# A change to a kernel

A Trainium2 kernel in raw Bass. Each change is traced through the code before it is run; then its result is given, and at the end why.

## The inputs

The reference program's inputs, by name, type and shape:

~~~text
L0_attn_x: float32 [32, 512, 256]
L0_attn_Wq: float32 [256, 256]
L0_attn_bq: float32 [256]
L0_attn_Wk: float32 [256, 256]
L0_attn_bk: float32 [256]
L0_attn_Wv: float32 [256, 256]
L0_attn_bv: float32 [256]
L0_attn_Wo: float32 [256, 256]
L0_attn_bo: float32 [256]
L0_ffn_ln_gamma: float32 [256]
L0_ffn_ln_beta: float32 [256]
L0_ffn_fc1_q: int32 [256, 1024]
L0_ffn_fc1_scales: float32 [2, 1024]
L0_ffn_fc1_bias: float32 [1024]
L0_ffn_fc2_q: int32 [1024, 256]
L0_ffn_fc2_scales: float32 [8, 256]
L0_ffn_fc2_bias: float32 [256]
~~~

## The kernel

This version passes the check below.

~~~python
from contextlib import ExitStack
import concourse.bass as bass
from concourse import mybir
import numpy as np
F32 = mybir.dt.float32
F32R = mybir.dt.float32r
I32 = mybir.dt.int32
ALU = mybir.AluOpType
ACT = mybir.ActivationFunctionType
P = 128
EPS = 1e-5
class Event:
    def __init__(self, sem, per, step=1, early=0):
        self.sem, self.per, self.step, self.early = sem, per, step, early
    def done(self, instruction):
        return instruction.then_inc(self.sem, self.step)
    def value(self, batch, k):
        return (batch + self.early) * (self.per * self.step) + (k + 1) * self.step
class Waiter:
    def __init__(self, engine, i):
        self.engine, self.i, self.known = engine, i, {}
    def alone(self, event, shift=0, k=None):
        self.need(event, shift, k)
        self.engine.sem_inc(self.idle, 1)
    def need(self, event, shift=0, k=None):
        k = event.per - 1 if k is None else k
        if self.known.get((id(event), shift), -1) >= k:
            return
        self.known[(id(event), shift)] = k
        value = event.value(self.i + shift, k)
        if not isinstance(value, int) or value > 0:
            self.engine.wait_ge(event.sem, value)
def build(nc, x, wq_t, bq, wk_t, bk, wv_t, bv, wo_t, bo, gamma, beta, q1, sc1, b1, q2, sc2, b2, out):
    B, S, D = x.shape
    F = q1.shape[1]
    HEADS = 16
    HD = D // HEADS
    C = S // P
    T = D // P
    HT = HEADS // T
    FT = F // P
    HALF = P // 2
    U = C * T
    HV = HT // 2
    G1, G2 = sc1.shape[0], sc2.shape[0]
    SLOTS = 4
    assert D == 2 * P and S == 4 * P and HD == 16 and G1 == T and G2 == FT
    x_v = x.rearrange("b (c p) d -> b p c d", p=P)
    out_v = out.rearrange("b (c p) d -> b p c d", p=P)
    with ExitStack() as ctx:
        def sb(name, shape, dtype=F32):
            return ctx.enter_context(nc.sbuf_tensor(name, shape, dtype))
        def bank(name):
            return ctx.enter_context(nc.psum_tensor(name, [P, 512], F32))
        def sem(name):
            return ctx.enter_context(nc.semaphore(name))
        w_hi = {n: sb(f"w{n}_hi", [P, T, D], F32R) for n in "qkvo"}
        w_lo = {n: sb(f"w{n}_lo", [P, T, D], F32R) for n in "qkvo"}
        w1_q = sb("w1_q", [P, T, F], F32R)
        w2_hi, w2_lo = sb("w2_hi", [P, FT, D], F32R), sb("w2_lo", [P, FT, D], F32R)
        ident = sb("ident", [P, P])
        head_ones = sb("head_ones", [P, P])
        causal = sb("causal", [P, P])
        head_col = sb("head_col", [P, HV])
        head_one = sb("head_one", [P, HT])
        ones = sb("ones", [P, 1])
        table_warm = sb("table_warm", [P, 1])
        minus_half = sb("minus_half", [P, C])
        bias_qk = sb("bias_qk", [P, 2, T])
        bias_qkm = sb("bias_qkm", [P, 2, T])
        bias_qk1 = sb("bias_qk1", [P, 2, T])
        scale_1 = sb("scale_1", [P, T, FT])
        bias_1 = sb("bias_1", [P, FT])
        beta_w1 = sb("beta_w1", [P, T, FT])
        bias_1in = sb("bias_1in", [P, FT])
        gamma_c, beta_c, bv_c = sb("gamma_c", [P, T]), sb("beta_c", [P, T]), sb("bv_c", [P, T])
        bias_o = sb("bias_o", [P, D])
        bias_2 = sb("bias_2", [P, D])
        x_in = sb("x_in", [P, C, D])
        xb = sb("xb", [P, C, D])
        x_hat = sb("x_hat", [P, C, D])
        xt_hi, xt_lo = sb("xt_hi", [P, T, S], F32R), sb("xt_lo", [P, T, S], F32R)
        clip = sb("clip", [P, 2, S])
        phi_q, phi_k = sb("phi_q", [P, T, S]), sb("phi_k", [P, T, S])
        qk = sb("qk", [P, T, S])
        qh_hi, qh_lo = sb("qh_hi", [P, T, HV, S], F32R), sb("qh_lo", [P, T, HV, S], F32R)
        k_hi, k_lo = sb("k_hi", [P, T, S], F32R), sb("k_lo", [P, T, S], F32R)
        k_tok = sb("k_tok", [P, C, D])
        v_pad = sb("v_pad", [P, C, HT * T // 2, 4, HD])
        probs = [sb(f"probs{n}", [P, HT, P]) for n in range(2)]
        state = sb("state", [P, 2, T, P])
        gt_hi, gt_lo = sb("gt_hi", [P, T, S], F32R), sb("gt_lo", [P, T, S], F32R)
        x1 = sb("x1", [P, C, D])
        hn2 = sb("hn2", [P, C, D])
        res = sb("res", [P, C, D])
        silu_f = sb("silu_f", [P, SLOTS, S])
        s_hi, s_lo = sb("s_hi", [P, FT, S], F32R), sb("s_lo", [P, FT, S], F32R)
        stats1, stats2 = sb("stats1", [P, C, 6]), sb("stats2", [P, C, 6])
        mv1, mv2 = sb("mv1", [P, C, 2]), sb("mv2", [P, C, 2])
        ve1, rstd1 = sb("ve1", [P, C]), sb("rstd1", [P, C])
        tiny = sb("tiny", [P, 6, C])
        stage_qkvo = {n: t for n, t in zip("qkvo", (phi_q, phi_k, k_tok, x1))}
        half_w2 = [P, FT // 2, D]
        def staged(ap, shape=None):
            ap = ap.rearrange("p a n -> p (a n)")
            return ap if shape is None else ap.rearrange("p (g n) -> p g n", n=shape[-1])
        w1_i = [staged(probs[t][:, :, :]) for t in range(T)]
        w2_i = [v_pad[:, 2 * n:2 * n + 2, :, :, :].rearrange("p c r a x -> p (c r a x)").rearrange("p (g n) -> p g n", n=D)
                for n in range(2)]
        sc2_b = [staged(silu_f[:, 2 * n:2 * n + 2, :], half_w2) for n in range(2)]
        w2_f = [hn2, res]
        num = [bank(f"num{t}") for t in range(T)]
        state_acc = bank("state_acc")
        sc = [bank(f"sc{r}") for r in range(2)]
        ring = [bank(f"ring{n}") for n in range(3)]
        USES = ["v1", "ht0", "ht1", "f1a", "f1b", "den0", "f2a", "f2b", "den1", "f3a", "f3b", "f4a", "f4b",
                "f5a", "f5b", "f6a", "f6b", "f7a", "f7b", "xt0", "xt1", "k0", "q0", "z0", "z1", "wo0", "wo1"]
        NEXT_USES = {"xt0", "xt1", "k0", "q0"}
        BORROWED = {"v0": state_acc, "kt0": sc[0], "kt1": sc[1], "f0a": num[0], "f0b": num[1]}
        FFN_USES = {"ht0", "ht1", "z0", "z1"} | {f"f{j}{ab}" for j in range(FT) for ab in "ab"}
        def qk_bank(is_q, m):
            return num[is_q] if m else ring_bank("kq"[is_q] + "0")
        def ring_bank(use):
            return BORROWED[use] if use in BORROWED else ring[USES.index(use) % 3]
        def ev(name, per, **more):
            return Event(sem(name), per, **more)
        load = ev("load", 1, step=16)
        ln1_st = ev("ln1_st", 1)
        ln1_mv = ev("ln1_mv", 1)
        ln1_ve = ev("ln1_ve", 1)
        ln1_r = ev("ln1_r", 1)
        xhat = ev("xhat", 1)
        e_xb = ev("e_xb", 1)
        xt_pe, xt_h, xt_l = ev("xt_pe", T), ev("xt_h", T), ev("xt_l", T)
        qk_pe, qk_exp, qk_clip, phi = ev("qk_pe", 2 * T), ev("qk_exp", 2 * T), ev("qk_clip", 2 * T), ev("phi", 2 * T)
        v_pe, v_sb = ev("v_pe", C // 2), ev("v_sb", C)
        kt_pe, kt_sb = ev("kt_pe", C // 2), ev("kt_sb", C // 2)
        kcum, qkcum = ev("kcum", T), ev("qkcum", T)
        e_kh, e_kl, e_qh, e_ql = ev("e_kh", T), ev("e_kl", T), ev("e_qh", T), ev("e_ql", T)
        sc_pe, masked = ev("sc_pe", U), ev("masked", 2 * U)
        upd_pe, snap = ev("upd_pe", C - 1), ev("snap", C - 1)
        av_pe = ev("av_pe", U)
        den_pe, den_sb, rden = ev("den_pe", T), ev("den_sb", T), ev("rden", U)
        attn, at_h, at_l = ev("attn", T), ev("at_h", T), ev("at_l", T)
        wo_pe, e_x1 = ev("wo_pe", C // 2), ev("e_x1", C // 2)
        ln2_v = ev("ln2_v", 7)
        ln2_p = ev("ln2_p", 2)
        e_hn2 = ev("e_hn2", 1)
        F_ = dict(early=1)
        e_hn, res_a, e_res = ev("e_hn", 1, **F_), ev("res_a", 1, **F_), ev("e_res", 1, **F_)
        ht_pe, ht_h, ht_l = ev("ht_pe", T, **F_), ev("ht_h", T, **F_), ev("ht_l", T, **F_)
        f_pe = ev("f_pe", T * FT, **F_)
        f_a, f_b = ev("f_a", FT, **F_), ev("f_b", FT, **F_)
        silu, sh, sl = ev("silu", FT, **F_), ev("sh", FT, **F_), ev("sl", FT, **F_)
        z_pe, e_out = ev("z_pe", C // 2, **F_), ev("e_out", C // 2, **F_)
        store = ev("store", 2, step=16, **F_)
        Waiter.idle = sem("idle")
        p_const, p_bias, p_dma = sem("p_const"), sem("p_bias"), sem("p_dma")
        p_wdma = {n: sem(f"p_wdma_{n}") for n in ("k", "q", "v", "o", "1", "2")}
        p_split_a, p_split_v, p_v, p_pe = sem("p_split_a"), sem("p_split_v"), sem("p_v"), sem("p_pe")
        LAST_READ = {
            "v1": (v_sb, 3), "ht0": (ht_l, 0), "ht1": (ht_l, 1), "den0": (den_sb, 0),
            "den1": (den_sb, 1), "z0": (e_out, 0), "z1": (e_out, 1), "wo0": (e_x1, 0), "wo1": (e_x1, 1),
            "xt0": (xt_l, 0), "xt1": (xt_l, 1), "k0": (phi, 0), "q0": (phi, 1),
        } | {f"f{j}{ab}": ((f_a, f_b)["ab".index(ab)], j) for j in range(FT) for ab in "ab"}
        def batch_shift(use):
            return -1 if use in FFN_USES else 1 if use in NEXT_USES else 0
        def free_bank(w, use, present):
            if use == "v0":
                w.need(snap, -1)
                return
            if use in ("kt0", "kt1"):
                w.need(masked, -1)
                return
            if use in ("f0a", "f0b"):
                w.need(*((phi, 0, 3) if "v1" in present else (attn, -1)))
                return
            n = USES.index(use)
            m = n - 1
            while True:
                earlier = m < 0
                other = USES[m % len(USES)]
                shift = batch_shift(other) - earlier
                exists = other in present or (earlier and not (isinstance(w.i, int) and w.i + shift >= B))
                if USES.index(other) % 3 == USES.index(use) % 3 and exists:
                    event, k = LAST_READ[other]
                    w.need(event, shift, k)
                    return
                m -= 1
        def pe_split3(e, target, pairs):
            n = 0
            for (lh, ll), (rh, rl) in pairs:
                for a, b in ((lh, rh), (lh, rl), (ll, rh)):
                    last = e.matmul(target, a, b, start=(n == 0), stop=(n == 3 * len(pairs) - 1))
                    n += 1
            return last
        def pe_projection(e, w, n, m, s, present):
            if m:
                w.need(attn, s - 1)
            else:
                free_bank(w, n + "0", present)
            cols = slice(m * P, (m + 1) * P)
            last = pe_split3(e, qk_bank("kq".index(n), m)[:, :], [
                ((w_hi[n][:, t, cols], w_lo[n][:, t, cols]), (xt_hi[:, t, :], xt_lo[:, t, :])) for t in range(T)])
            qk_pe.done(last)
        def pe_tokens(e, w, n, lhs, use, present, event):
            free_bank(w, use, present)
            for h in range(2):
                toks = slice((2 * int(use[-1]) + h) * P, (2 * int(use[-1]) + h + 1) * P)
                last = pe_split3(e, ring_bank(use)[:, h * D:(h + 1) * D], [
                    ((lhs[0][:, t, toks], lhs[1][:, t, toks]), (w_hi[n][:, t, :], w_lo[n][:, t, :])) for t in range(T)])
            event.done(last)
        def pe_transposes(e, w, src, t, use, present, event):
            free_bank(w, use, present)
            for c in range(C):
                last = e.transpose(ring_bank(use)[:, c * P:(c + 1) * P], src[:, c, t * P:(t + 1) * P], ident[:, :])
            event.done(last)
        def pe_iteration(e, i, A, Fn, N):
            w = Waiter(e, i)
            present = {u for u in USES if (Fn if u in FFN_USES else N if u in NEXT_USES else A)}
            def x_transposes():
                w.need(xhat, 1)
                for t in range(T):
                    pe_transposes(e, w, x_hat, t, f"xt{t}", present, xt_pe)
            def ffn_in():
                w.need(e_hn2, -1)
                for t in range(T):
                    pe_transposes(e, w, hn2, t, f"ht{t}", present, ht_pe)
            def fc1(j):
                if not Fn:
                    return
                w.need(ht_l, -1)
                cols = slice(j * P, (j + 1) * P)
                for t in range(T):
                    use = f"f{j}{'ab'[t]}"
                    free_bank(w, use, present)
                    e.matmul(ring_bank(use)[:, :], w1_q[:, t, cols], gt_hi[:, t, :], start=True, stop=False)
                    f_pe.done(e.matmul(ring_bank(use)[:, :], w1_q[:, t, cols], gt_lo[:, t, :], start=False, stop=True))
            def fc2(c):
                if not Fn:
                    return
                w.need(sh, -1)
                w.need(sl, -1)
                n, h = divmod(c, 2)
                if h == 0:
                    free_bank(w, f"z{n}", present)
                toks = slice(c * P, (c + 1) * P)
                last = pe_split3(e, ring_bank(f"z{n}")[:, h * D:(h + 1) * D], [
                    ((s_hi[:, j, toks], s_lo[:, j, toks]), (w2_hi[:, j, :], w2_lo[:, j, :])) for j in range(FT)])
                if h:
                    z_pe.done(last)
            def k_transposes(n):
                w.need(phi, 0, 2)
                free_bank(w, f"kt{n}", present)
                for h in range(2):
                    for t in range(T):
                        c = 2 * n + h
                        last = e.transpose(ring_bank(f"kt{n}")[:, (h * T + t) * P:(h * T + t + 1) * P],
                                           phi_k[:, t, c * P:(c + 1) * P], ident[:, :])
                kt_pe.done(last)
            def scores(u):
                c, t = divmod(u, T)
                w.need(e_kl, 0, t)
                w.need(*((masked, 0, 2 * u - 1) if u else (kt_sb, 0)))
                toks = slice(c * P, (c + 1) * P)
                for n, (ks, qs) in enumerate(((k_hi, qh_hi), (k_lo, qh_hi), (k_hi, qh_lo))):
                    if n == 0:
                        w.need(e_qh, 0, t)
                    if n == 2:
                        w.need(e_ql, 0, t)
                    for r in range(2):
                        half = slice(r * HALF, (r + 1) * HALF)
                        last = e.matmul(sc[r][:, :], ks[half, t, toks], qs[half, t, :, toks],
                                        start=(n == 0), stop=(n == 2))
                sc_pe.done(last)
            def from_state(u):
                c, t = divmod(u, T)
                if c:
                    w.need(snap, 0, c - 1)
                    e.matmul(num[t][:, c * P:(c + 1) * P], state[:, (c - 1) % 2, t, :], phi_q[:, t, c * P:(c + 1) * P],
                             start=False, stop=False, skip_group_check=True)
            def update_state(c):
                w.need(kt_sb, 0, c // 2)
                w.need(v_sb, 0, max(c, 1))
                if c:
                    w.need(snap, 0, c - 1)
                for t in range(T):
                    last = e.matmul(state_acc[:, t * P:(t + 1) * P], k_tok[:, c, t * P:(t + 1) * P],
                                    v_pad[:, c, t * HT // 2:(t + 1) * HT // 2, 0:4:3, :],
                                    start=(c == 0 and t == 0), stop=True, skip_group_check=True)
                upd_pe.done(last)
            def values(u):
                c, t = divmod(u, T)
                w.need(masked, 0, 2 * u + 1)
                w.need(v_sb, 0, c)
                if c == 0:
                    w.need(phi, 0)
                    if Fn:
                        w.need(f_b, -1, 0)
                for odd in range(2):
                    for pair in range(HT // 2):
                        last = e.matmul(
                            num[t][32 * pair:32 * pair + 32, c * P:(c + 1) * P],
                            v_pad[:, c, t * HT // 2 + pair, 2 * odd:2 * odd + 2, :],
                            probs[u % 2][:, 2 * pair + odd, :],
                            start=(c == 0 and odd == 0), stop=(odd == 1), skip_group_check=True)
                av_pe.done(last)
            def denominator(t):
                w.need(qkcum, 0, t)
                free_bank(w, f"den{t}", present)
                den_pe.done(e.matmul(ring_bank(f"den{t}")[:, :], head_ones[:, :], qk[:, t, :], start=True, stop=True))
            def project_kq(m):
                if N:
                    w.need(xt_l, 1)
                    pe_projection(e, w, "k", m, 1, present)
                    pe_projection(e, w, "q", m, 1, present)
            def project_v(n):
                if A:
                    w.need(xt_l)
                    pe_tokens(e, w, "v", (xt_hi, xt_lo), f"v{n}", present, v_pe)
            project_v(0)
            if Fn:
                ffn_in()
            project_v(1)
            if A:
                k_transposes(0)
                k_transposes(1)
            fc1(0)
            fc1(1)
            if A:
                update_state(0)
                scores(0)
                denominator(0)
            fc1(2)
            if A:
                scores(1)
                values(0)
                denominator(1)
            for u in range(2, U):
                if u < 7:
                    fc1(u + 1)
                if A:
                    if u % T == 0 and u // T < C - 1:
                        update_state(u // T)
                    scores(u)
                if u == 6 and N:
                    x_transposes()
                if A:
                    from_state(u - 1)
                    values(u - 1)
            project_kq(0)
            fc2(0)
            if A:
                from_state(U - 1)
                values(U - 1)
            fc2(1)
            if A:
                w.need(at_l)
                for n in range(2):
                    pe_tokens(e, w, "o", (gt_hi, gt_lo), f"wo{n}", present, wo_pe)
            project_kq(1)
            fc2(2)
            fc2(3)
        def ve_norm_x(e, w, s):
            w.need(load, s)
            for c in range(C):
                last = e.bn_stats(stats1[:, c, :], x_in[:, c, :])
            ln1_st.done(last)
            w.alone(ln1_st, s)
            for c in range(C):
                last = e.bn_aggr(mv1[:, c, :], stats1[:, c, :])
            ln1_mv.done(last)
            w.need(ln1_mv, s)
            ln1_ve.done(e.tensor_scalar(ve1[:, :], mv1[:, :, 1], EPS, None, ALU.add))
        def ve_x_hat(e, w, s, c):
            w.need(ln1_r, s)
            w.need(xt_pe, s - 1)
            last = e.tensor_scalar(x_hat[:, c, :], x_in[:, c, :], mv1[:, c, 0:1], rstd1[:, c:c + 1],
                                   ALU.subtract, ALU.mult)
            if c == C - 1:
                xhat.done(last)
        def ve_lo(e, w, bank_, hi, lo, t, hi_event, shift, event):
            w.need(hi_event, shift, t)
            event.done(e.tensor_tensor(lo[:, t, :], bank_, hi[:, t, :].bitcast(F32), ALU.subtract))
        def ve_iteration(e, i, A, Fn, N, preparation=(None, None, None)):
            w = Waiter(e, i)
            def features(n, s):
                m, is_q = n // 2, n % 2
                w.need(qk_exp, s, n)
                w.need(av_pe, s - 1, U - T + m)
                dst = phi_q if is_q else phi_k
                phi.done(e.scalar_tensor_tensor(
                    out=dst[:, m, :], in0=qk_bank(is_q, m)[:, :], scalar=bias_qk1[:, 1 - is_q, m:m + 1],
                    in1=clip[:, n % 2, :], op0=ALU.add, op1=ALU.max))
            def features_(n):
                if N:
                    features(n, 1)
            def cumulate(t, s):
                w.need(phi, s, 2 * t)
                w.need(attn, s - 1)
                kcum.done(e.tensor_tensor_scan(qk[:, t, :], ones[:, 0:1].to_broadcast([P, S]), phi_k[:, t, :], 0.0,
                                               ALU.mult, ALU.add))
            def split_lo(t, s):
                w.need(sc_pe, s - 1, U - T + t)
                w.need(e_qh, s, t)
                for v in range(HV):
                    last = e.scalar_tensor_tensor(
                        out=qh_lo[:, t, v, :], in0=phi_q[:, t, :], scalar=head_col[:, v:v + 1],
                        in1=qh_hi[:, t, v, :].bitcast(F32), op0=ALU.mult, op1=ALU.subtract)
                e_ql.done(last)
            def ffn_sum(j):
                if not Fn:
                    return
                w.need(f_a, -1, j)
                w.need(f_pe, -1, T * j + 1)
                slot = silu_f[:, j % SLOTS, :]
                f_b.done(e.scalar_tensor_tensor(out=slot, in0=ring_bank(f"f{j}b")[:, :], scalar=scale_1[:, 1, j:j + 1],
                                                in1=slot, op0=ALU.mult, op1=ALU.add))
            def mask(u):
                w.need(sc_pe, 0, u)
                if u >= 2:
                    w.need(av_pe, 0, u - 2)
                else:
                    w.need(av_pe, -1)
                for r in range(2):
                    masked.done(e.tensor_tensor(
                        probs[u % 2][:, r * HV:(r + 1) * HV, :], sc[r][:, :].rearrange("p (h q) -> p h q", h=HV),
                        causal[:, None, :].to_broadcast([P, HV, P]), ALU.mult))
            def snapshot(c):
                w.need(upd_pe, 0, c)
                if c >= 2:
                    w.need(av_pe, 0, T * c - 1)
                else:
                    w.need(av_pe, -1)
                snap.done(e.tensor_tensor(state[:, c % 2, :, :], state_acc[:, 0:T * P].rearrange("p (t f) -> p t f", t=T),
                                          head_ones[:, None, :].to_broadcast([P, T, P]), ALU.mult))
            def reciprocals(t, n):
                w.need(den_sb, 0, t)
                part = qk[:, t, n * P:(n + 1) * P]
                rden.done(e.reciprocal(part, part))
            def final(n):
                w.need(z_pe, -1, n)
                w.need(e_res, -1)
                cs = slice(2 * n, 2 * n + 2)
                e_out.done(e.scalar_tensor_tensor(
                    out=res[:, cs, :], in0=ring_bank(f"z{n}")[:, :].rearrange("p (c d) -> p c d", c=2), scalar=0.5,
                    in1=res[:, cs, :], op0=ALU.mult, op1=ALU.add))
            if Fn:
                for t in range(T):
                    w.need(ht_h, -1, t)
                    ht_l.done(e.scalar_tensor_tensor(
                        out=gt_lo[:, t, :], in0=ring_bank(f"ht{t}")[:, :], scalar=gamma_c[:, t:t + 1],
                        in1=gt_hi[:, t, :].bitcast(F32), op0=ALU.mult, op1=ALU.subtract))
            if A:
                split_lo(1, 0)
            ffn_sum(0)
            ffn_sum(1)
            if A:
                snapshot(0)
                mask(0)
            if N:
                ve_norm_x(e, w, 1)
            if preparation[0]:
                preparation[0]()
            ffn_sum(2)
            if A:
                mask(1)
            if A:
                reciprocals(0, 0)
            for u in range(2, U):
                if u < 7:
                    ffn_sum(u + 1)
                if A:
                    mask(u)
                    if u % T == 0 and u // T < C - 1:
                        snapshot(u // T)
                    reciprocals(*divmod(u - 1, C))
                if N and 2 <= u < 2 + C:
                    ve_x_hat(e, w, 1, u - 2)
                if Fn and 2 <= u < 2 + C:
                    c = u - 2
                    w.need(store, -2)
                    last = e.tensor_scalar(res[:, c, :], x1[:, c, :], mv2[:, c, 0:1], tiny[:, 1, c:c + 1],
                                           ALU.subtract, ALU.mult)
                    if c == C - 1:
                        e_hn.done(last)
                if N and u == 6:
                    for t in range(T):
                        ve_lo(e, w, ring_bank(f"xt{t}")[:, :], xt_hi, xt_lo, t, xt_h, 1, xt_l)
            if A:
                reciprocals(T - 1, C - 1)
            def attention(t):
                w.need(rden)
                w.need(av_pe, 0, U - T + t)
                attn.done(e.tensor_tensor(qk[:, t, :], num[t][:, :], qk[:, t, :], ALU.mult))
            if A:
                attention(0)
            if preparation[1]:
                preparation[1]()
            features_(0)
            features_(1)
            if preparation[2]:
                preparation[2]()
            if A:
                ve_lo(e, w, qk[:, 0, :], gt_hi, gt_lo, 0, at_h, 0, at_l)
                attention(1)
                ve_lo(e, w, qk[:, 1, :], gt_hi, gt_lo, 1, at_h, 0, at_l)
            if Fn:
                final(0)
            if N:
                split_lo(0, 1)
                cumulate(0, 1)
            if A:
                w.need(e_xb)
                w.need(e_res, -1)
                for n in range(2):
                    w.need(wo_pe, 0, n)
                    cs = slice(2 * n, 2 * n + 2)
                    e_x1.done(e.tensor_tensor(x1[:, cs, :], ring_bank(f"wo{n}")[:, :].rearrange("p (c d) -> p c d", c=2),
                                              xb[:, cs, :], ALU.add))
                w.need(e_x1)
                for c in range(C):
                    last = e.bn_stats(stats2[:, c, :], x1[:, c, :])
                ln2_v.done(last)
                w.alone(ln2_v, 0, 0)
                for c in range(C):
                    last = e.bn_aggr(mv2[:, c, :], stats2[:, c, :])
                ln2_v.done(last)
                w.need(ln2_v, 0, 1)
                ln2_v.done(e.tensor_scalar(tiny[:, 0, :], mv2[:, :, 1], EPS, None, ALU.add))
                features_(2)
                w.need(ln2_p, 0, 0)
                ln2_v.done(e.tensor_tensor(tiny[:, 2, :], tiny[:, 1, :], tiny[:, 1, :], ALU.mult))
                w.need(ln2_v, 0, 3)
                ln2_v.done(e.tensor_tensor(tiny[:, 2, :], tiny[:, 2, :], mv2[:, :, 1], ALU.mult))
                w.need(ln2_v, 0, 4)
                ln2_v.done(e.tensor_scalar(tiny[:, 3, :], tiny[:, 2, :], EPS, None, ALU.add))
                features_(3)
                w.need(ln2_p, 0, 1)
                ln2_v.done(e.tensor_tensor(tiny[:, 5, :], tiny[:, 4, :], tiny[:, 1, :], ALU.mult))
                w.need(ln2_v)
                w.need(ht_pe, -1)
                for c in range(C):
                    last = e.tensor_scalar(hn2[:, c, :], x1[:, c, :], mv2[:, c, 0:1], tiny[:, 5, c:c + 1],
                                           ALU.subtract, ALU.mult)
                e_hn2.done(last)
            else:
                features_(2)
                features_(3)
            if Fn:
                final(1)
            if N:
                cumulate(1, 1)
        def ac_iteration(e, i, A, Fn, N):
            w = Waiter(e, i)
            def transposed_hi(use, t, pe_event, hi, shift, event):
                w.need(pe_event, shift, t)
                event.done(e.activation(hi[:, t, :], ring_bank(use)[:, :], ACT.Copy))
            def ffn_scaled(j):
                if not Fn:
                    return
                w.need(f_pe, -1, T * j)
                if j >= SLOTS:
                    w.need(sl, -1, j - SLOTS)
                else:
                    w.need(sl, -2)
                f_a.done(e.activation(silu_f[:, j % SLOTS, :], ring_bank(f"f{j}a")[:, :], ACT.Identity,
                                      bias=bias_1[:, j:j + 1], scale=scale_1[:, 0, j:j + 1]))
            def ffn_silu(j):
                if not Fn:
                    return
                slot = silu_f[:, j % SLOTS, :]
                w.need(f_b, -1, j)
                silu.done(e.activation(slot, slot, ACT.Silu))
                w.need(silu, -1, j)
                w.need(z_pe, -2)
                sh.done(e.activation(s_hi[:, j, :], slot, ACT.Copy))
            def k_split_hi(t, s):
                w.need(sc_pe, s - 1, U - T + t)
                w.need(phi, s, 2 * t)
                e_kh.done(e.activation(k_hi[:, t, :], phi_k[:, t, :], ACT.Copy))
            def q_split_hi(t, s, heads=range(HV)):
                w.need(phi, s, 2 * t + 1)
                for v in heads:
                    last = e.activation(qh_hi[:, t, v, :], phi_q[:, t, :], ACT.Copy, scale=head_col[:, v:v + 1])
                if v == HV - 1:
                    e_qh.done(last)
            def exponentials(t, s):
                for n in (2 * t, 2 * t + 1):
                    m, is_q = n // 2, n % 2
                    w.need(qk_pe, s, n)
                    if n >= 2:
                        w.need(phi, s, n - 2)
                    else:
                        w.need(phi, s - 1)
                    part = clip[:, n % 2, :]
                    qk_clip.done(e.activation(part, qk_bank(is_q, m)[:, :], ACT.Relu,
                                              bias=bias_qkm[:, 1 - is_q, m:m + 1], scale=-1.0))
                    w.need(qk_clip, s, n)
                    qk_exp.done(e.activation(part, part, ACT.Exp, scale=-1.0))
            if Fn:
                for t in range(T):
                    w.need(wo_pe, -1)
                    w.need(ht_pe, -1, t)
                    ht_h.done(e.activation(gt_hi[:, t, :], ring_bank(f"ht{t}")[:, :], ACT.Copy,
                                           scale=gamma_c[:, t:t + 1]))
            if A:
                for c in range(C):
                    w.need(v_pe, 0, c // 2)
                    if c == 0:
                        w.need(av_pe, -1)
                    h = c % 2
                    v_sb.done(e.activation(
                        v_pad[:, c, :, 0:4:3, :],
                        ring_bank(f"v{c // 2}")[:, h * D:(h + 1) * D].rearrange("p (r a x) -> p r a x", a=2, x=HD),
                        ACT.Copy))
            if A:
                for n in range(2):
                    w.need(kt_pe, 0, n)
                    w.need(upd_pe, -1)
                    kt_sb.done(e.activation(k_tok[:, 2 * n:2 * n + 2, :],
                                            ring_bank(f"kt{n}")[:, :].rearrange("p (c d) -> p c d", c=2), ACT.Copy))
            ffn_scaled(0)
            ffn_scaled(1)
            ffn_silu(0)
            if A:
                w.need(den_pe, 0, 0)
                den_sb.done(e.activation(qk[:, 0, :], ring_bank("den0")[:, :], ACT.Copy))
            ffn_scaled(2)
            ffn_silu(1)
            if A:
                w.need(den_pe, 0, 1)
                den_sb.done(e.activation(qk[:, 1, :], ring_bank("den1")[:, :], ACT.Copy))
            for j in range(3, FT - 1):
                ffn_scaled(j)
                ffn_silu(j - 1)
            ffn_scaled(FT - 1)
            if N:
                for t in range(T):
                    w.need(v_pe, 0)
                    transposed_hi(f"xt{t}", t, xt_pe, xt_hi, 1, xt_h)
            ffn_silu(FT - 2)
            ffn_silu(FT - 1)
            if N:
                e.activation(table_warm[:, 0:1], ones[:, 0:1], ACT.Exp)
                exponentials(0, 1)
            def attention_hi(t):
                if A:
                    w.need(attn, 0, t)
                    w.need(f_pe, -1)
                    at_h.done(e.activation(gt_hi[:, t, :], qk[:, t, :], ACT.Copy))
            attention_hi(0)
            if N:
                k_split_hi(0, 1)
                q_split_hi(0, 1, range(HV // 2))
            attention_hi(1)
            if N:
                q_split_hi(0, 1, range(HV // 2, HV))
                exponentials(1, 1)
                k_split_hi(1, 1)
                q_split_hi(1, 1)
        def po_norm(e, w, s):
            w.need(ln1_ve, s)
            w.need(xhat, s - 1)
            ln1_r.done(e.tensor_tensor(rstd1[:, :], ve1[:, :], minus_half[:, :], ALU.pow))
        def po_xb(e, w, s):
            w.need(load, s)
            w.need(e_x1, s - 1)
            if isinstance(w.i, int) and w.i < 0:
                e.wait_ge(p_v, V_W2)
                e.memset(v_pad[:, :, :, :, :], 0.0).then_inc(p_const, 1)
                e.wait_ge(p_v, V_BIAS_O)
            e_xb.done(e.tensor_tensor(xb[:, :, :], x_in[:, :, :], bias_o[:, None, :].to_broadcast([P, C, D]), ALU.add))
        def po_iteration(e, i, A, Fn, N):
            w = Waiter(e, i)
            def ffn_lo(j):
                if not Fn:
                    return
                w.need(sh, -1, j)
                w.need(z_pe, -2)
                sl.done(e.tensor_tensor(s_lo[:, j, :], silu_f[:, j % SLOTS, :], s_hi[:, j, :].bitcast(F32), ALU.subtract))
            if N:
                po_norm(e, w, 1)
            ffn_lo(0)
            ffn_lo(1)
            ffn_lo(2)
            for j in range(3, FT - 1):
                ffn_lo(j)
            if Fn:
                w.need(e_hn, -1)
                res_a.done(e.tensor_tensor(res[:, :, :], x1[:, :, :], res[:, :, :], ALU.add))
            ffn_lo(FT - 1)
            if Fn:
                w.need(res_a, -1)
                e_res.done(e.tensor_tensor(res[:, :, :], res[:, :, :], bias_2[:, None, :].to_broadcast([P, C, D]), ALU.add))
            def split_lo(t, s):
                w.need(e_kh, s, t)
                w.need(sc_pe, s - 1, U - T + t)
                e_kl.done(e.tensor_tensor(k_lo[:, t, :], phi_k[:, t, :], k_hi[:, t, :].bitcast(F32), ALU.subtract))
            if N:
                split_lo(0, 1)
                po_xb(e, w, 1)
            if A:
                w.need(ln2_v, 0, 2)
                ln2_p.done(e.tensor_tensor(tiny[:, 1, :], tiny[:, 0, :], minus_half[:, :], ALU.pow))
                w.need(ln2_v, 0, 5)
                ln2_p.done(e.tensor_tensor(tiny[:, 4, :], tiny[:, 3, :], minus_half[:, :], ALU.pow))
            if N:
                for t in range(T):
                    w.need(kcum, 1, t)
                    w.need(phi, 1, 2 * t + 1)
                    qkcum.done(e.tensor_tensor(qk[:, t, :], qk[:, t, :], phi_q[:, t, :], ALU.mult))
                split_lo(1, 1)
        def sp_load(e, w, s, batch):
            w.need(xhat, s - 1)
            w.need(e_xb, s - 1)
            load.done(e.dma_start(x_in[:, :, :], x_v[batch]))
        def sp_iteration(e, i, A, Fn, N, N2):
            w = Waiter(e, i)
            for n in range(2):
                if Fn:
                    w.need(e_out, -1, n)
                    cs = slice(2 * n, 2 * n + 2)
                    store.done(e.dma_start(out_v[i - 1][:, cs, :], res[:, cs, :]))
                if N2 and n == 0:
                    sp_load(e, w, 2, i + 2)
        def run(e, iteration, **kinds):
            iteration(e, 0, True, False, True)
            with e.Fori(1, B - 1) as i:
                iteration(e, i, True, True, True)
            iteration(e, B - 1, True, True, False)
            iteration(e, B, False, True, False)
        def early(e, *events):
            for v in events:
                e.sem_inc(v.sem, v.per * v.step)
        block = ctx.enter_context(nc.Block())
        WORDER = "kqvo"
        DMAS = 8
        V_W2, V_W1, V_BIAS_O = 3, 4, 5
        V_ALL = 6
        CONSTS = 6 + 6 + 1 + 1
        def stage_of(n):
            return stage_qkvo[n][:, 0:T, 0:D]
        @block.sync
        def _(e):
            e.dma_start(x_in[:, :, :], x_v[0]).then_inc(load.sem, 16)
            src = {"q": wq_t, "k": wk_t, "v": wv_t, "o": wo_t}
            for n in WORDER:
                e.dma_start(stage_of(n), src[n].rearrange("(t p) n -> p t n", p=P)).then_inc(p_wdma[n], 16)
            for n in range(2):
                e.dma_start(w2_i[n].bitcast(I32), q2[n * F // 2:(n + 1) * F // 2, :].rearrange("(g p) n -> p g n", p=P))\
                    .then_inc(p_wdma["2"], 16)
                e.dma_start(sc2_b[n],
                            sc2[n * FT // 2:(n + 1) * FT // 2, :].rearrange("(a g) n -> a g n", a=1)
                            .to_broadcast([P, FT // 2, D])).then_inc(p_wdma["2"], 16)
            for t in range(T):
                e.dma_start(w1_i[t].bitcast(I32), q1[t * P:(t + 1) * P, :]).then_inc(p_wdma["1"], 16)
            early(e, store)
            w = Waiter(e, -1)
            sp_load(e, w, 2, 1)
            sp_iteration(e, 0, True, False, True, True)
            with e.Fori(1, B - 2) as i:
                sp_iteration(e, i, True, True, True, True)
            sp_iteration(e, B - 2, True, True, True, False)
            sp_iteration(e, B - 1, True, True, False, False)
            sp_iteration(e, B, False, True, False, False)
            e.wait_ge(store.sem, store.value(B - 1, 1))
        @block.scalar
        def _(e):
            with nc.allow_non_contiguous_dma("small bias vectors, a feature per partition"):
                for dst, src in ((bias_qk[:, 0, :], bq), (bias_qk[:, 1, :], bk)):
                    e.dma_start(dst, src.rearrange("(t p) -> p t", p=P)).then_inc(p_bias, 16)
                for dst, src in ((bv_c[:, :], bv), (beta_c[:, :], beta), (gamma_c[:, :], gamma), (bias_1in[:, :], b1),
                                 *((scale_1[:, t, :], sc1[t]) for t in range(T))):
                    e.dma_start(dst, src.rearrange("(t p) -> p t", p=P)).then_inc(p_dma, 16)
            e.dma_start(bias_o[:, :], bo.rearrange("(a d) -> a d", a=1).to_broadcast([P, D])).then_inc(p_dma, 16)
            e.dma_start(bias_2[:, :], b2.rearrange("(a d) -> a d", a=1).to_broadcast([P, D])).then_inc(p_dma, 16)
            for n in WORDER:
                e.wait_ge(p_wdma[n], 16)
                e.activation(w_hi[n][:, :, :], stage_of(n), ACT.Copy).then_inc(p_split_a, 1)
            early(e, ht_h, silu, sh, f_a)
            e.wait_ge(p_v, 2)
            ac_iteration(e, -1, False, False, True)
            e.wait_ge(p_const, CONSTS)
            e.wait_ge(p_v, V_W2)
            for n in range(2):
                e.activation(w2_hi[:, n * FT // 2:(n + 1) * FT // 2, :], w2_f[n][:, :, :], ACT.Copy)\
                    .then_inc(p_split_a, 1)
            run(e, ac_iteration)
        @block.gpsimd
        def _(e):
            for tile_, value in ((ident, 0.0), (head_ones, 1.0), (causal, 1.0), (head_one, 1.0)):
                e.memset(tile_[:], value).then_inc(p_const, 1)
            e.memset(ones[:, :], 1.0).then_inc(p_const, 1)
            e.memset(minus_half[:, :], -0.5).then_inc(p_const, 1)
            e.wait_ge(p_const, 6)
            n = 6
            def select(ap, compare, base, pattern, mult, fill):
                nonlocal n
                e.affine_select(out=ap, in_=ap, compare_op=compare, fill=fill, base=base, pattern=pattern,
                                channel_multiplier=mult).then_inc(p_const, 1)
                n += 1
                e.wait_ge(p_const, n)
            select(ident[:, :], ALU.not_equal, 0, [[-1, P]], 1, 1.0)
            blocks = head_ones[:, :].rearrange("p (h x) -> p h x", x=HD)
            select(blocks, ALU.is_ge, 0, [[-HD, HT], [0, HD]], 1, 0.0)
            select(blocks, ALU.is_ge, HD - 1, [[HD, HT], [0, HD]], -1, 0.0)
            select(head_one[:, :], ALU.is_ge, 0, [[-HD, HT]], 1, 0.0)
            select(head_one[:, :], ALU.is_ge, HD - 1, [[HD, HT]], -1, 0.0)
            select(causal[:, :], ALU.is_ge, 0, [[1, P]], -1, 0.0)
            e.tensor_tensor(head_col[:, :], head_one[:, 0:HV], head_one[:, HV:HT], ALU.add).then_inc(p_const, 1)
            early(e, res_a, e_res, sl)
            po_iteration(e, -1, False, False, True)
            run(e, po_iteration)
        @block.vector
        def _(e):
            def weights_lo(names):
                for n in names:
                    e.wait_ge(p_split_a, WORDER.index(n) + 1)
                    e.tensor_tensor(w_lo[n][:, :, :], stage_of(n), w_hi[n][:, :, :].bitcast(F32), ALU.subtract)\
                        .then_inc(p_split_v, 1)
            def projections():
                weights_lo("kq")
                e.wait_ge(p_bias, 16 * 2)
                e.tensor_scalar(bias_qk1[:, :, :], bias_qk[:, :, :], 1.0, None, ALU.add).then_inc(p_v, 1)
                e.tensor_scalar(bias_qkm[:, :, :], bias_qk[:, :, :], -1.0, None, ALU.mult).then_inc(p_v, 1)
            def ffn_weights():
                e.wait_ge(p_wdma["2"], 16 * 4)
                for n in range(2):
                    last = e.scalar_tensor_tensor(out=w2_f[n][:, :, :], in0=w2_i[n].bitcast(I32), scalar=-128.0,
                                                  in1=sc2_b[n], op0=ALU.add, op1=ALU.mult)
                last.then_inc(p_v, 1)
                e.wait_ge(p_wdma["1"], 16 * T)
                for t in range(T):
                    last = e.tensor_scalar(w1_q[:, t, :], w1_i[t].bitcast(I32), -128.0, None, ALU.add)
                last.then_inc(p_v, 1)
            early(e, ht_l, f_b, e_out, e_hn)
            ve_iteration(e, -1, False, False, True, (projections, lambda: weights_lo("vo"), ffn_weights))
            e.wait_ge(p_pe, 1)
            e.tensor_tensor(bias_o[:, :], sc[0][:, 0:D], bias_o[:, :], ALU.add).then_inc(p_v, 1)
            e.tensor_scalar(bias_2[:, :], bias_2[:, :], 0.5, None, ALU.mult).then_inc(p_v, 1)
            e.wait_ge(p_pe, 2)
            e.tensor_tensor(beta_w1[:, :, :], sc[1][:, 0:T * FT].rearrange("p (t j) -> p t j", t=T), scale_1[:, :, :],
                            ALU.mult).then_inc(p_v, 1)
            e.wait_ge(p_v, V_ALL + 1)
            e.tensor_tensor(beta_w1[:, 0, :], beta_w1[:, 0, :], beta_w1[:, 1, :], ALU.add).then_inc(p_v, 1)
            e.wait_ge(p_v, V_ALL + 2)
            e.tensor_tensor(bias_1[:, :], beta_w1[:, 0, :], bias_1in[:, :], ALU.add).then_inc(p_v, 1)
            for n in range(2):
                e.wait_ge(p_split_a, len(WORDER) + 1 + n)
                rows = slice(n * FT // 2, (n + 1) * FT // 2)
                last = e.tensor_tensor(w2_lo[:, rows, :], w2_f[n][:, :, :], w2_hi[:, rows, :].bitcast(F32), ALU.subtract)
            last.then_inc(p_split_v, 1)
            run(e, ve_iteration)
        @block.tensor
        def _(e):
            e.wait_ge(p_const, 7)
            early(e, ht_pe, f_pe, z_pe)
            e.wait_ge(p_split_v, 2)
            pe_iteration(e, -1, False, False, True)
            e.wait_ge(p_dma, 16 * DMAS)
            for t in range(T):
                last = e.matmul(sc[0][:, 0:D], bv_c[:, t:t + 1].to_broadcast([P, P]), stage_of("o")[:, t, :],
                                start=(t == 0), stop=(t == T - 1))
            last.then_inc(p_pe, 1)
            e.wait_ge(p_v, V_W1)
            for t in range(T):
                for j in range(FT):
                    last = e.matmul(sc[1][:, t * FT + j:t * FT + j + 1], w1_q[:, t, j * P:(j + 1) * P].bitcast(F32),
                                    beta_c[:, t:t + 1], start=True, stop=True)
            last.then_inc(p_pe, 1)
            e.wait_ge(p_v, V_ALL + 1)
            e.wait_ge(p_split_v, len(WORDER))
            run(e, pe_iteration)
_INS = ["x", "wq_t", "bq", "wk_t", "bk", "wv_t", "bv", "wo_t", "bo", "gamma", "beta", "q1", "sc1", "b1", "q2", "sc2", "b2"]
def kernel(L0_attn_x, L0_attn_Wq, L0_attn_bq, L0_attn_Wk, L0_attn_bk, L0_attn_Wv, L0_attn_bv, L0_attn_Wo, L0_attn_bo,
           L0_ffn_ln_gamma, L0_ffn_ln_beta, L0_ffn_fc1_q, L0_ffn_fc1_scales, L0_ffn_fc1_bias,
           L0_ffn_fc2_q, L0_ffn_fc2_scales, L0_ffn_fc2_bias):
    import concourse.bacc as bacc
    from concourse.bass_utils import run_bass_kernel_spmd
    values = dict(zip(_INS, (
        L0_attn_x, np.asarray(L0_attn_Wq).T, L0_attn_bq, np.asarray(L0_attn_Wk).T, L0_attn_bk,
        np.asarray(L0_attn_Wv).T, L0_attn_bv, np.asarray(L0_attn_Wo).T, L0_attn_bo,
        L0_ffn_ln_gamma, L0_ffn_ln_beta, L0_ffn_fc1_q, L0_ffn_fc1_scales, L0_ffn_fc1_bias,
        L0_ffn_fc2_q, L0_ffn_fc2_scales, L0_ffn_fc2_bias)))
    nc = bacc.Bacc("TRN2", target_bir_lowering=False, num_devices=1)
    arrays, args = {}, []
    for name in _INS:
        a = np.ascontiguousarray(values[name])
        arrays[f"in_{name}"] = a
        args.append(nc.dram_tensor(f"in_{name}", a.shape, mybir.dt.from_np(a.dtype), kind="ExternalInput").ap())
    out = nc.dram_tensor("out", arrays["in_x"].shape, F32, kind="ExternalOutput").ap()
    build(nc, *args, out)
    r = run_bass_kernel_spmd(nc, [arrays], core_ids=[0])
    return r.results[0]["out"]
~~~

## The check

Each version is built for the chip and then run in the instruction-level simulator with its race detector on. The run must end, and the outputs must be finite and agree with the reference within bounds. A version can fail by a data race, a semaphore race, a deadlock, NaN or inf, wrong values, a read of memory that it has not written, or a refusal by the build. The simulator fills memory that was never written with NaN and refuses most reads of bytes that still belong to an earlier tile.

## Change 1, to the kernel above

~~~diff
--- before.py
+++ after.py
@@ -137,7 +137,16 @@
         kt_pe, kt_sb = ev("kt_pe", C // 2), ev("kt_sb", C // 2)
         kcum, qkcum = ev("kcum", T), ev("qkcum", T)
         e_kh, e_kl, e_qh, e_ql = ev("e_kh", T), ev("e_kl", T), ev("e_qh", T), ev("e_ql", T)
-        sc_pe, masked = ev("sc_pe", U), ev("masked", 2 * U)
+        sc_pe = ev("sc_pe", U)
+        POOL_MASKS = (2, 3, 4, 5)
+        VE_MASKS = [range(U), [u for u in range(U) if u not in POOL_MASKS]]
+        masked = [ev(f"masked{r}", len(VE_MASKS[r])) for r in range(2)]
+        copied, po_masked = ev("copied", len(POOL_MASKS)), ev("po_masked", len(POOL_MASKS))
+        def need_masked(w, u, r):
+            if u in VE_MASKS[r]:
+                w.need(masked[r], 0, VE_MASKS[r].index(u))
+            else:
+                w.need(po_masked, 0, POOL_MASKS.index(u))
         upd_pe, snap = ev("upd_pe", C - 1), ev("snap", C - 1)
         av_pe = ev("av_pe", U)
         den_pe, den_sb, rden = ev("den_pe", T), ev("den_sb", T), ev("rden", U)
@@ -170,7 +179,7 @@
                 w.need(snap, -1)
                 return
             if use in ("kt0", "kt1"):
-                w.need(masked, -1)
+                w.need(masked[int(use[-1])], -1)
                 return
             if use in ("f0a", "f0b"):
                 w.need(*((phi, 0, 3) if "v1" in present else (attn, -1)))
@@ -261,7 +270,8 @@
             def scores(u):
                 c, t = divmod(u, T)
                 w.need(e_kl, 0, t)
-                w.need(*((masked, 0, 2 * u - 1) if u else (kt_sb, 0)))
+                if u == 0:
+                    w.need(kt_sb, 0)
                 toks = slice(c * P, (c + 1) * P)
                 for n, (ks, qs) in enumerate(((k_hi, qh_hi), (k_lo, qh_hi), (k_hi, qh_lo))):
                     if n == 0:
@@ -269,6 +279,10 @@
                     if n == 2:
                         w.need(e_ql, 0, t)
                     for r in range(2):
+                        if r and u - 1 in POOL_MASKS:
+                            w.need(copied, 0, POOL_MASKS.index(u - 1))
+                        elif u:
+                            need_masked(w, u - 1, r)
                         half = slice(r * HALF, (r + 1) * HALF)
                         last = e.matmul(sc[r][:, :], ks[half, t, toks], qs[half, t, :, toks],
                                         start=(n == 0), stop=(n == 2))
@@ -291,7 +305,8 @@
                 upd_pe.done(last)
             def values(u):
                 c, t = divmod(u, T)
-                w.need(masked, 0, 2 * u + 1)
+                for r in range(2):
+                    need_masked(w, u, r)
                 w.need(v_sb, 0, c)
                 if c == 0:
                     w.need(phi, 0)
@@ -361,6 +376,17 @@
             project_kq(1)
             fc2(2)
             fc2(3)
+        def half_probs(u, r):
+            return probs[u % 2][:, r * HV:(r + 1) * HV, :]
+        def mask_half(e, w, u, r):
+            w.need(sc_pe, 0, u)
+            if u >= 2:
+                w.need(av_pe, 0, u - 2)
+            else:
+                w.need(av_pe, -1)
+            masked[r].done(e.tensor_tensor(
+                half_probs(u, r), sc[r][:, :].rearrange("p (h q) -> p h q", h=HV),
+                causal[:, None, :].to_broadcast([P, HV, P]), ALU.mult))
         def ve_norm_x(e, w, s):
             w.need(load, s)
             for c in range(C):
@@ -417,15 +443,8 @@
                 f_b.done(e.scalar_tensor_tensor(out=slot, in0=ring_bank(f"f{j}b")[:, :], scalar=scale_1[:, 1, j:j + 1],
                                                 in1=slot, op0=ALU.mult, op1=ALU.add))
             def mask(u):
-                w.need(sc_pe, 0, u)
-                if u >= 2:
-                    w.need(av_pe, 0, u - 2)
-                else:
-                    w.need(av_pe, -1)
-                for r in range(2):
-                    masked.done(e.tensor_tensor(
-                        probs[u % 2][:, r * HV:(r + 1) * HV, :], sc[r][:, :].rearrange("p (h q) -> p h q", h=HV),
-                        causal[:, None, :].to_broadcast([P, HV, P]), ALU.mult))
+                for r in range(1 if u in POOL_MASKS else 2):
+                    mask_half(e, w, u, r)
             def snapshot(c):
                 w.need(upd_pe, 0, c)
                 if c >= 2:
@@ -631,9 +650,16 @@
             if A:
                 w.need(den_pe, 0, 1)
                 den_sb.done(e.activation(qk[:, 1, :], ring_bank("den1")[:, :], ACT.Copy))
+            def copy_scores(u):
+                if A and u in POOL_MASKS:
+                    w.need(sc_pe, 0, u)
+                    w.need(av_pe, 0, u - 2)
+                    copied.done(e.activation(half_probs(u, 1), sc[1][:, :].rearrange("p (h q) -> p h q", h=HV), ACT.Copy))
             for j in range(3, FT - 1):
                 ffn_scaled(j)
+                copy_scores(j - 1)
                 ffn_silu(j - 1)
+            copy_scores(FT - 2)
             ffn_scaled(FT - 1)
             if N:
                 for t in range(T):
@@ -683,14 +709,15 @@
                 po_norm(e, w, 1)
             ffn_lo(0)
             ffn_lo(1)
-            ffn_lo(2)
-            for j in range(3, FT - 1):
+            for j in range(2, FT):
+                if A and j in POOL_MASKS:
+                    w.need(copied, 0, POOL_MASKS.index(j))
+                    po_masked.done(e.tensor_tensor(half_probs(j, 1), half_probs(j, 1),
+                                                   causal[:, None, :].to_broadcast([P, HV, P]), ALU.mult))
                 ffn_lo(j)
             if Fn:
                 w.need(e_hn, -1)
                 res_a.done(e.tensor_tensor(res[:, :, :], x1[:, :, :], res[:, :, :], ALU.add))
-            ffn_lo(FT - 1)
-            if Fn:
                 w.need(res_a, -1)
                 e_res.done(e.tensor_tensor(res[:, :, :], res[:, :, :], bias_2[:, None, :].to_broadcast([P, C, D]), ALU.add))
             def split_lo(t, s):
~~~

### Trace

1. The diff, hunk by hunk.
 - Semaphores: `masked` (per 16) becomes `masked[0]` (per 8) and `masked[1]` (per 4); `copied` and `po_masked` (per 4 each) and `need_masked` are new.
 - `free_bank`: kt0/kt1 wait on `masked[0]`/`masked[1]` of the previous batch.
 - `scores`: the wait before rewriting sc[r] moves inside the matmul loop, per half.
 - `values`: waits for both halves through `need_masked`.
 - New helpers `half_probs`, `mask_half`; the Vector `mask` does only r=0 for u in 2..5.
 - ScalarE: `copy_scores` copies sc[1] to the second half of probs[u%2].
 - GpSimd: multiplies that half by `causal` in place; `ffn_lo(7)` now precedes `res_a`.

2. Names and counts. U = C*T = 4*2 = 8; USES runs to f7, so FT = 8. `VE_MASKS[0]` = 0..7 and `VE_MASKS[1]` = [0,1,6,7]. VectorE increments `masked[0]` at eight masks and `masked[1]` at u = 0,1,6,7, so 8 and 4 per batch. `copied`: j = 3..6 gives `copy_scores(2..5)`, and `copy_scores(6)` falls outside the tuple, so 4. `po_masked`: j = 2..5 gives 4. All fire exactly when A holds, like their waits, for batches 0 to B-1. Each semaphore has one incrementing engine, so in-order counts identify the event. Three more semaphores bring the kernel to about 72. No old use of `masked` as a single Event remains.

3. Operand legality. The copy reads PSUM and writes SBUF fp32 on ScalarE. The Pool `tensor_tensor` takes `half_probs` and `causal`, both SBUF; the Trainium skill's PSUM page forbids GpSimd any PSUM operand, and there is none. Shapes are [P,8,128] on both sides, since sc[1] is 512 = 8*64 columns.

4. That last shape needs correction: HT = HEADS//T = 8 and HV = 4, so the half is [P,4,128] = 512 elements, equal to the bank and to `causal[:, None, :].to_broadcast([P, HV, P])`. Half 1 is heads 4..7 of probs and half 0 is heads 0..3, so the VectorE write at r=0 and the ScalarE write are disjoint.

5. Can PE overwrite sc[1] before ScalarE has read it? For `scores(3)`, r=0 takes `need_masked(w,2,0)`, value 3 of `masked[0]` in batch 0; r=1 takes `w.need(copied, 0, 0)`, value 1. For `scores(6)`, r=1 waits `copied` index 3. For `scores(7)`, u-1 = 6 gives `masked[1]` index 2. For `scores(2)`, `masked[1]` index 1. The waits precede the n=0 matmul of their half; n=1,2 find them in `known`. Each rewrite follows its bank's reader, so no bank conflict arises either: the engines meet only on different banks, sc[0] against sc[1].

6. Across batches: the last readers of both banks are the VectorE masks of u = 7. `w.need(masked[int(use[-1])], -1)` waits the whole previous batch count; for batch 0 the value is 0 and the wait is omitted. The prologue reads of sc are covered by PE's `e.wait_ge(p_v, V_ALL + 1)`. `scores(0)` has no masked wait, but `w.need(kt_sb, 0)` waits for both kt copies, so both borrowed banks are read.

7. Probs, second half. The writer for u=2 is ScalarE after `w.need(av_pe, 0, u - 2)`, so `values(0)` has finished reading probs[0]. GpSimd rewrites after `copied`. `values(2)` waits `masked[0]` index 2 and `po_masked` index 0. For u=6, VectorE writes after av_pe index 4, which followed `po_masked` index 2. u=3 and u=5 behave alike on probs[1]. Staged w1 bytes in probs were read before V_W1, which PE awaited before run. Successive Pool masks lie on the same partition ranges per core, and another instruction's output is only read through a semaphore, so the Q7 core skew does no harm.

8. Does the new chain deadlock? ScalarE order: scaled3, copy2, silu2, scaled4, copy3, silu3, scaled5, copy4, silu4, scaled6, copy5, silu5, scaled7.
 - u=2 on PE: fc1(3), scores(2), values(1). copy2 needs sc_pe 2 and av_pe 0, both earlier.
 - u=3: fc1(4) needs f_a 3 (before copy2); scores(3) needs mask(2) and copy2; values(2) needs Pool mask 2, behind `ffn_lo(0)`, `ffn_lo(1)`, whose sh 0, 1 precede scaled3.
 - u=4: fc1(5) needs f_b 3 and f_a 4. scaled4 needs sl 0, done; scores(4) needs copy3, which needs av_pe 1. values(3) needs Pool mask 3 behind `ffn_lo(2)`; sh 2 comes right after copy2.
 - u=5: fc1(6) needs f_b 4 and f_a 5; scaled5 needs sl 1. copy4 needs av_pe 2, from values(2) at u=3.
 - u=6: fc1(7) needs f_b 5 and f_a 6; scaled6 needs sl 2, and Pool's `ffn_lo(2)` waits only for copy2 beyond its old needs. scores(6) needs copy5, which needs av_pe 3. scaled7 needs sl 3, after Pool mask 3.
 - x_transposes: xt1's bank needs f_a 7, which depends on none of the later PE work; values(5) then needs Pool mask 5 behind `ffn_lo(4)`, whose silu4 precedes scaled6.
 Every edge points backward, so no cycle closes.

9. Is `ffn_lo(7)` ahead of `res_a` harmful? sh 7 comes after xt copies on ScalarE, which need xt_pe and v_pe. These need xhat and no e_res. VectorE reaches `final(0)` and the x1 write, which wait e_res, only later. res itself is still ordered by e_hn, then res_a, then e_res. No cycle.

10. Other phases. With Fn False in batch 0, scaled and silu return, but copies and Pool masks run under A; `po_norm` first waits ln1_ve, whose VectorE work follows mask(0) only. For i = -1 and i = B, A is False and neither the increments nor the waits occur. The loop's symbolic values are (i+shift)*4 + k + 1, consistent with a total of 4 per batch.

11. Lost waits. PE formerly awaited both VectorE halves before `scores(u)`; now Pool's half is awaited only at `values(u-1)`, the sole reader of probs. Writers of k_hi, k_lo and qh_lo wait sc_pe; q_split_hi waits phi, which follows av_pe of that tile. None leaned on the removed wait. Values are unchanged: a copy followed by a multiplication by 0 or 1 equals the direct multiplication.

12. Weighing. No fault was found. The riskiest new access is PE's restart of sc[1] in `scores(u)` after a ScalarE read, closed by `w.need(copied, 0, POOL_MASKS.index(u - 1))`; the in-place Pool mask is closed by `need_masked` in `values`. The forecast is that the version passes.

Verdict before the run: it passes the check (chance of passing: 92 in 100).

### Result

The version passed the check.

## Why change 1 passed

A near version was refused by the build:

~~~text
ValueError: I-633 (InstTensorTensor): ins[0], tensor 'sc1', is in PSUM, which the Pool engine (nc.gpsimd) cannot read or write, and the compiler refuses it. Issue this instruction on nc.vector or nc.scalar, or give it a tensor in SBUF
  line 821, in _: run(e, po_iteration)
  line 735, in run: iteration(e, 0, True, False, True)
  line 696, in po_iteration: mask_half(e, w, j, 1)
  line 376, in mask_half: masked[r].done(e.tensor_tensor(
~~~

From that version to this one (the hunks that bear on the fault; 2 others are left out):

~~~diff
--- before.py
+++ after.py
@@ -139,5 +139,13 @@
         e_kh, e_kl, e_qh, e_ql = ev("e_kh", T), ev("e_kl", T), ev("e_qh", T), ev("e_ql", T)
         sc_pe = ev("sc_pe", U)
-        masked = [ev(f"masked{r}", U) for r in range(2)]
+        POOL_MASKS = (2, 3, 4, 5)
+        VE_MASKS = [range(U), [u for u in range(U) if u not in POOL_MASKS]]
+        masked = [ev(f"masked{r}", len(VE_MASKS[r])) for r in range(2)]
+        copied, po_masked = ev("copied", len(POOL_MASKS)), ev("po_masked", len(POOL_MASKS))
+        def need_masked(w, u, r):
+            if u in VE_MASKS[r]:
+                w.need(masked[r], 0, VE_MASKS[r].index(u))
+            else:
+                w.need(po_masked, 0, POOL_MASKS.index(u))
         upd_pe, snap = ev("upd_pe", C - 1), ev("snap", C - 1)
         av_pe = ev("av_pe", U)
@@ -272,6 +280,8 @@
                         w.need(e_ql, 0, t)
                     for r in range(2):
-                        if u:
-                            w.need(masked[r], 0, u - 1)
+                        if r and u - 1 in POOL_MASKS:
+                            w.need(copied, 0, POOL_MASKS.index(u - 1))
+                        elif u:
+                            need_masked(w, u - 1, r)
                         half = slice(r * HALF, (r + 1) * HALF)
                         last = e.matmul(sc[r][:, :], ks[half, t, toks], qs[half, t, :, toks],
@@ -297,5 +307,5 @@
                 c, t = divmod(u, T)
                 for r in range(2):
-                    w.need(masked[r], 0, u)
+                    need_masked(w, u, r)
                 w.need(v_sb, 0, c)
                 if c == 0:
@@ -640,7 +651,14 @@
                 w.need(den_pe, 0, 1)
                 den_sb.done(e.activation(qk[:, 1, :], ring_bank("den1")[:, :], ACT.Copy))
+            def copy_scores(u):
+                if A and u in POOL_MASKS:
+                    w.need(sc_pe, 0, u)
+                    w.need(av_pe, 0, u - 2)
+                    copied.done(e.activation(half_probs(u, 1), sc[1][:, :].rearrange("p (h q) -> p h q", h=HV), ACT.Copy))
             for j in range(3, FT - 1):
                 ffn_scaled(j)
+                copy_scores(j - 1)
                 ffn_silu(j - 1)
+            copy_scores(FT - 2)
             ffn_scaled(FT - 1)
             if N:
@@ -694,5 +712,7 @@
             for j in range(2, FT):
                 if A and j in POOL_MASKS:
-                    mask_half(e, w, j, 1)
+                    w.need(copied, 0, POOL_MASKS.index(j))
+                    po_masked.done(e.tensor_tensor(half_probs(j, 1), half_probs(j, 1),
+                                                   causal[:, None, :].to_broadcast([P, HV, P]), ALU.mult))
                 ffn_lo(j)
             if Fn:
~~~

The move was easiest to break at the bank. The scores of half 1 lie in PSUM `sc[1]`, and GpSimd may not touch PSUM. The near version called `mask_half(e, w, j, 1)` from `po_iteration`, so a Pool `tensor_tensor` took `sc[1]` as input. The message names `ins[0], tensor 'sc1', is in PSUM`, and the Trainium skill's PSUM page gives the same rule.

Here ScalarE reads the bank with `copied.done(e.activation(half_probs(u, 1), sc[1][:, :]` and writes SBUF. Pool then multiplies `half_probs(j, 1)` by `causal`, both SBUF, so no Pool operand is in PSUM.

The detour rests on three orders, among others. PE may restart `sc[1]` in `scores(u)`, u = 3..6, only after `w.need(copied, 0, POOL_MASKS.index(u - 1))`: for `scores(3)` in batch 0 that is value 1, for `scores(6)` value 4. `values(u)` must read the masked half, not the raw copy, and `need_masked(w, u, r)` sends u = 2..5 at r = 1 to `po_masked`. The Pool multiply itself follows `w.need(copied, 0, POOL_MASKS.index(j))`. Counts agree: `masked[0]` 8, `masked[1]` 4, `copied` 4, `po_masked` 4 per batch, each from one engine. The near run shows only the refusal; dropping any of these waits is not run.

On a chip. No chip run of this version is shown, and a pass in the simulator leaves that open.

The trace in hindsight. Step 3 decided the operand rule and step 5 the restart of the bank; steps 7 and 8 closed the probs order and the cycle.

False: step 3, "Shapes are [P,8,128] on both sides" and "512 = 8*64 columns". `HV` is 4, so [P,4,128], 4*128 = 512, as step 4 corrects. Step 10, "follows mask(0) only": in batch 0 `ve_norm_x` also follows `split_lo(1, 0)` and `snapshot(0)`. The factor 4 in that step's symbolic values leaves out `masked[0]`, which counts 8 per batch. Step 11, "the sole reader of probs": the Pool multiply reads its half too, ordered by `copied` and `po_masked`. None changes the finding.

The pass agrees with step 8's absence of a cycle and step 9's reordering of `ffn_lo(7)`, in the simulator. No step rested on left-out lines.

To carry over. When work on a PSUM bank moves to GpSimd, check that each Pool operand is in SBUF. If another engine copies it out first, check that the bank's next writer waits for that copy and the consumer waits for the Pool result.
